# A change to a kernel

A Trainium2 kernel in raw Bass. Each change is traced through the code before it is run; then its result is given, and at the end why.

## The inputs

The reference program's inputs, by name, type and shape:

~~~text
x: float32 [2, 512, 512]
ctx_2048: float32 [2, 1024, 512]
mask_BxS2_bk0: bool [2, 1024]
L0_attn_wq: float32 [512, 2048]
L0_attn_wk: float32 [512, 512]
L0_attn_wv: float32 [512, 128]
L0_attn_wo: float32 [512, 512]
L0_ffn_Wg: float32 [2, 512, 8]
L0_ffn_bg: float32 [2, 8]
L0_ffn_Wup: float32 [6, 512, 256]
L0_ffn_bup: float32 [6, 256]
L0_ffn_Wsw: float32 [6, 256, 256]
L0_ffn_bsw: float32 [6, 256]
L0_ffn_Wdn: float32 [6, 256, 512]
L0_ffn_bdn: float32 [6, 512]
L0_ffn_Wsu: float32 [512, 512]
L0_ffn_bsu: float32 [512]
L0_ffn_Wsa: float32 [256, 256]
L0_ffn_bsa: float32 [256]
L0_ffn_Wsd: float32 [512, 512]
L0_ffn_bsd: float32 [512]
L1_attn_W_Q: float32 [16, 512, 128]
L1_attn_W_K: float32 [16, 512, 128]
L1_attn_W_V: float32 [16, 512, 128]
L1_attn_W_O: float32 [16, 128, 512]
L1_attn_b_Q: float32 [16, 128]
L1_attn_b_K: float32 [16, 128]
L1_attn_b_V: float32 [16, 128]
L1_attn_b_O: float32 [512]
L1_ffn_W1: float32 [7, 512, 512]
L1_ffn_Wg: float32 [7, 512, 512]
L1_ffn_W2: float32 [7, 512, 512]
L1_ffn_Ws1: float32 [512, 512]
L1_ffn_Wsg: float32 [512, 512]
L1_ffn_Ws2: float32 [512, 512]
L1_ffn_gate_w: float32 [512, 7]
L1_ffn_gate_b: float32 [7]
L1_ffn_biases: float32 [7]
~~~

## The kernel

This version passes the check below. Parts that the changes do not touch are left out, as marked.

~~~python
from contextlib import ExitStack
import numpy as np
import concourse.bass as bass
from concourse import mybir
ALU = mybir.AluOpType
ACT = mybir.ActivationFunctionType
AX = mybir.AxisListType
F32 = mybir.dt.float32
F16 = mybir.dt.float16
F32R = mybir.dt.float32r
BF16 = mybir.dt.bfloat16
U8 = mybir.dt.uint8
I32 = mybir.dt.int32
U32 = mybir.dt.uint32
P = 128
B, S, D = 2, 512, 512
NT = B * S // P
KD = D // P
QT = S // P
S2 = 1024
CT = S2 // P
H = 16
DQK = 128
KVH = 4
REP = H // KVH
DV = D // H
WIN, FRONT = 128, 64
NE = 8
E0 = 256
SLOTS = 5
TILES = 30
# ... lines 32 to 34 left out
WS = 2.0 ** 8
PS_ = 2.0 ** 10
# ... lines 37 to 39 left out
def need(engine, sem, value):
    if isinstance(value, int) and value <= 0:
        return
    engine.wait_ge(sem, value)
# ... lines 44 to 52 left out
class Core:
    def __init__(self, nc, ctx, inputs, out):
        self.nc, self.ctx, self.inp, self.out = nc, ctx, inputs, out
        self.n = 0
        self.sems = []
        self.X = self.sb(ctx, "X", [P, NT, D], F32)
        self.XTh = self.sb(ctx, "XTh", [P, KD, B * S], F16)
        self.XTl = self.sb(ctx, "XTl", [P, KD, B * S], F16)
        self.ident = self.sb(ctx, "ident", [P, P], F32)
        self.identb = self.sb(ctx, "identb", [P, P], BF16)
        self.PS = ctx.enter_context(nc.psum_tensor("PS", [P, 8, 512], F32))
# ... lines 64 to 70 stand in the diff
    def sem(self, ctx, name):
        self.n += 1
        if not self.sems:
            ctx.callback(self.free_sems)
        self.sems.append(self.nc.alloc_semaphore(f"{name}_{self.n}"))
        return self.sems[-1]
# ... lines 77 to 80 left out
class Norm:
    LATE = 3
    def __init__(self, c, ctx, ready, banks, to=None, norm=True, X=None, store=False):
        self.c, self.ready, self.banks, self.norm, self.to_dram = c, ready, banks, norm, store
        self.X = c.X if X is None else X
        self.XTh, self.XTl, self.scale = to or (c.XTh, c.XTl, XS)
        self.stats = c.sb(ctx, "stats", [P, NT, 6], F32)
        self.mv = c.sb(ctx, "mv", [P, NT, 2], F32)
        self.veps = c.sb(ctx, "veps", [P, NT], F32)
        self.std = c.sb(ctx, "std", [P, NT], F32)
        self.rstd = c.sb(ctx, "rstd", [P, NT], F32)
        self.stats_done = c.sem(ctx, "stats_done")
        self.mv_done = c.sem(ctx, "mv_done")
        self.veps_done = c.sem(ctx, "veps_done")
        self.std_done = c.sem(ctx, "std_done")
        self.rstd_done = c.sem(ctx, "rstd_done")
        self.normed = c.sem(ctx, "normed")
        self.turned = c.sem(ctx, "turned")
        self.xt_hi = c.sem(ctx, "xt_hi")
        self.xt_lo = c.sem(ctx, "xt_lo")
        self.stored = c.sem(ctx, "stored")
# ... lines 102 to 119 left out
    def bank(self, t):
# ... lines 121 to 135 left out
    def low(self, dve, t):
        part = (slice(None), slice(None), slice(t * P, (t + 1) * P))
        dve.wait_ge(self.xt_hi, t + 1)
        self.c.nc.vector.scalar_tensor_tensor(out=self.XTl[part], in0=self.bank(t).rearrange("p (k q) -> p k q", k=KD),
                                              scalar=self.scale, in1=plain(self.XTh[part]), op0=ALU.mult,
                                              op1=ALU.subtract).then_inc(self.xt_lo, 1)
# ... lines 142 to 159 left out
    def store(self, sp):
        if self.to_dram:
            y = self.c.out.rearrange("(t p) d -> p t d", p=P)
            for t in range(NT):
# ... lines 164 to 170 stand in the diff
        ident_in = c.sem(ctx, "ident_in")
        norm = Norm(c, ctx, lambda t: (x_in[t], 16), (0, 1, 2, 3), norm=False)
        block = ctx.enter_context(nc.Block())
        @block.sync
        def _(sp):
# ... lines 176 to 181 stand in the diff
            for t in range(NT + norm.LATE):
                norm.pe_step(pe, t)
# ... lines 184 to 188 left out
        def _(dve):
            dve.wait_ge(ident_in, 16)
# ... lines 191 to 196 stand in the diff
        self.c, self.W, self.wg, self.bias, self.n, self.top, self.selection_bias = c, W, wg, bias, n, top, selection_bias
        self.XTh, self.XTl, self.xs = xt or (c.XTh, c.XTl, XS)
        part, self.wsc = (F32R, 1.0) if xt else (F16, WS)
        self.w32 = c.sb(ctx, "gate_w32", [P, KD, n], F32)
        self.wh = c.sb(ctx, "gate_wh", [P, KD, n], part)
        self.wl = c.sb(ctx, "gate_wl", [P, KD, n], part)
        self.bb = c.sb(ctx, "gate_bias", [P, n], F32)
        self.sel_b = c.sb(ctx, "gate_selection", [P, n], F32)
        self.below = c.sb(ctx, "below", [P, 8, 8], F32)
# ... lines 206 to 208 left out
        self.gt = c.sb(ctx, "gt", [P, NT, n, n], F32)
        self.eq = c.sb(ctx, "eq", [P, NT, n, n], F32)
# ... lines 211 to 213 left out
        self.gate_in = c.sem(ctx, "gate_in")
        self.gate_parts = c.sem(ctx, "gate_parts")
# ... lines 216 to 223 left out
    def load(self, sp):
        sp.dma_start(self.w32[:], self.wg.rearrange("(k p) n -> p k n", p=P)).then_inc(self.gate_in, 16)
        sp.dma_start(self.bb[:], self.bias.partition_broadcast(P)).then_inc(self.gate_in, 16)
        sp.dma_start(self.below[:], self.c.inp["c_below"].partition_broadcast(P)).then_inc(self.gate_in, 16)
        selection = self.selection_bias if self.selection_bias is not None else self.bias
        sp.dma_start(self.sel_b[:], selection.partition_broadcast(P)).then_inc(self.gate_in, 16)
    def logits(self, pe):
        pe.wait_ge(self.gate_parts, 2)
# ... lines 232 to 244 left out
    def copy(self, act):
        for b in range(B):
            act.wait_ge(self.products_done, b + 1)
            self.c.nc.scalar.activation(self.gT[:, b, :], self.c.PS[0:self.n, 6 + b, :], ACT.Copy,
                                        scale=1.0 / (self.xs * self.wsc)).then_inc(self.copied, 1)
    def exp(self, act):
        act.wait_ge(self.shifted, 1)
        self.c.nc.scalar.activation(self.E[:], self.E[:], ACT.Exp).then_inc(self.exp_done, 1)
    def split(self, dve):
        nc = self.c.nc
        dve.wait_ge(self.gate_in, 64)
        nc.vector.tensor_scalar(self.wh[:], self.w32[:], self.wsc, None, ALU.mult).then_inc(self.gate_parts, 1)
        dve.wait_ge(self.gate_parts, 1)
        nc.vector.scalar_tensor_tensor(out=self.wl[:], in0=self.w32[:], scalar=self.wsc, in1=plain(self.wh[:]),
                                       op0=ALU.mult, op1=ALU.subtract).then_inc(self.gate_parts, 1)
    def choose(self, dve):
        nc, n, W = self.c.nc, self.n, self.W
        G, K, E, gt, eq, rank, m, total = self.G, self.K, self.E, self.gt, self.eq, self.rank, self.m, self.total
        count = [0]
        def link(instruction):
            count[0] += 1
            instruction.then_inc(self.step, 1)
            dve.wait_ge(self.step, count[0])
# ... lines 268 to 274 left out
        nc.vector.tensor_tensor(E[:], G[:], over_e(m), ALU.subtract).then_inc(self.shifted, 1)
# ... lines 276 to 294 left out
        link(nc.vector.scalar_tensor_tensor(out=E[:], in0=rank[:], scalar=float(self.top), in1=E[:],
                                            op0=ALU.is_lt, op1=ALU.mult))
        link(nc.vector.tensor_reduce(total[:], E[:], AX.X, ALU.add))
# ... lines 298 to 349 stand in the diff
                last = products(pe, c.PS[0:self.Q, 6 + b, :], (self.wh[:, k, :], self.wl[:, k, :]),
                                (c.XTh[:, k, tok], c.XTl[:, k, tok]), start=(k == 0), stop=(k == KD - 1))
# ... lines 352 to 359 left out
    def counts(self, pe):
        c, n = self.c, self.Q
        bank = c.PS[:, self.BANK, :]
        flat = self.sel16[:].rearrange("p t e -> p (t e)")
        pe.wait_ge(self.selected, 1)
        pe.matmul(bank[:, self.POS:self.POS + NT * n], self.before[:], flat, start=True, stop=False, skip_group_check=True)
        for s in range(1, NT):
            pe.matmul(bank[:, self.POS + s * n:self.POS + NT * n], self.ones[:], flat[:, 0:(NT - s) * n], start=False,
                      stop=(s == NT - 1), skip_group_check=True)
        for t in range(NT):
# ... lines 370 to 375 stand in the diff
                                    scale=1.0 / (XS * WS)).then_inc(self.copied, 1)
# ... lines 377 to 391 stand in the diff
        dve.wait_ge(self.step, self.links)
# ... lines 393 to 396 left out
    def select(self, dve):
        v, n = self.c.nc.vector, self.Q
        link = lambda i: self.link(dve, i)
        G, K, E, m = self.G, self.K, self.E, self.m
        over = lambda a: a[:].unsqueeze(2).broadcast_to([P, NT, n])
# ... lines 402 to 408 stand in the diff
        v.tensor_tensor(E[:], G[:], over(m), ALU.subtract).then_inc(self.shifted, 1)
# ... lines 410 to 416 left out
        link(v.tensor_tensor(self.eq[:], self.eq[:], below, ALU.mult))
        link(v.tensor_tensor(self.gt[:], self.gt[:], self.eq[:], ALU.add))
# ... lines 419 to 425 stand in the diff
        row = lambda a: a[:].unsqueeze(2).broadcast_to([P, n, n])
        column = lambda a: a[:].unsqueeze(1).broadcast_to([P, n, n])
# ... lines 428 to 438 left out
        one = lambda a: a.unsqueeze(1).broadcast_to([1, n, n])
# ... lines 440 to 451 left out
        for i in range(3):
            a = v.scalar_tensor_tensor(out=self.pick[:, i], in0=self.order[:], scalar=float(i), in1=self.sel[:],
                                       op0=ALU.is_equal, op1=ALU.mult)
        link(a)
# ... lines 456 to 463 stand in the diff
        link(v.tensor_scalar(self.wrap[:], self.q[:], float(SLOTS), -float(SLOTS), ALU.is_ge, ALU.mult))
# ... lines 465 to 469 left out
    def weigh(self, dve):
        v, n, E, m = self.c.nc.vector, self.Q, self.E, self.m
        link = lambda i: self.link(dve, i)
# ... lines 473 to 478 left out
        wide = lambda a: a[:].rearrange("p c t e -> p c (t e)")
        link(v.tensor_tensor(wide(self.picked), wide(self.pick), flat, ALU.mult))
        v.tensor_reduce(self.weight[:], self.picked[:], AX.X, ALU.add).then_inc(self.weighed, 1)
def phase_ffn1(c, W, gate, **end):
# ... lines 483 to 511 stand in the diff
        dram = [c.inp[k] for k in ("ffn1_W1", "ffn1_Wg", "ffn1_W2")]
        XTU = 2
# ... lines 514 to 519 left out
        def split_in(j):
            for first, entry, count in ((0, 2, 5), (17, 7, 1), (25, 8, 1)):
                if first <= j < first + 3 * count:
                    return 3 * entry + j - first
# ... lines 524 to 531 stand in the diff
                    if n == 3:
                        sp.wait_ge(route.ids_done, 1)
# ... lines 534 to 536 left out
                else:
                    src = dram[i][NE - 1].rearrange("(k p) n -> p k n", p=P)
                sp.dma_start(st[:, n % 2], src).then_inc(w_in[n % 2], 16)
# ... lines 540 to 551 stand in the diff
                    limit = pool.value_load(route.bases[0:1, 5 + i:6 + i], min_val=16, max_val=16 * TILES)
                    pool.wait_ge(stored, limit)
                    pool.sem_inc(c.pool_passed, 1)
# ... lines 555 to 565 stand in the diff
                n = before_shared(b * KD + m)
# ... lines 567 to 575 left out
            def shared_down(b, q, slot):
# ... lines 577 to 581 left out
                elif q < 2:
                    pe.wait_ge(added, QT)
                else:
                    pe.wait_ge(added, QT + 3 * NT + q - 1)
                tok = slice(q * P, (q + 1) * P)
                for k in range(KD):
                    last = products(pe, c.PS[:, 6 + t % 2, :], (Gh[:, k, tok], Gl[:, k, tok]),
# ... lines 589 to 598 stand in the diff
                need(pe, gl_done, KD + j)
# ... lines 600 to 625 left out
                last.then_inc(down_done, 1)
# ... lines 627 to 636 stand in the diff
            turn_x(0)
            pe.wait_ge(route.tabled, 2)
            before = None
            for j in range(TILES):
                slot = pe.value_load(route.ring[0:1, j:j + 1], min_val=0, max_val=SLOTS - 1)
                due = pe.value_load(route.due[0:1, j:j + 1], min_val=6, max_val=LOADS)
                pe.wait_ge(w_ready, due)
# ... lines 644 to 649 left out
                before = slot
            last_slot = (ENTRIES - 1) % SLOTS
            pe.wait_ge(w_ready, LOADS)
# ... lines 653 to 659 left out
        def _(act):
            def split_hi(n):
                slot, i = split_at(n)
                act.wait_ge(w_in[n % 2], 16 * (n // 2 + 1))
                nc.scalar.activation(WB[:, slot, 2 * i], st[:, n % 2], ACT.Copy, scale=WS).then_inc(w_hi, 1)
            def silu(n, bank):
                act.wait_ge(up1_done, n + 1)
                need(act, g_done, n)
                nc.scalar.activation(s32[:], c.PS[:, bank, :], ACT.Silu, scale=1.0 / (XS * WS)).then_inc(silu_done, 1)
            def shared_g(b, m):
                n = before_shared(b * KD + m)
                act.wait_ge(g_done, n + 1)
# ... lines 672 to 684 stand in the diff
                nc.scalar.activation(th[:, j % 2], c.PS[:, XTU, :].rearrange("p (k q) -> p k q", k=KD), ACT.Copy,
# ... lines 686 to 694 left out
            def put(j):
                act.wait_ge(down_done, j + 1)
                need(act, stored, 16 * j)
# ... lines 698 to 723 stand in the diff
                n = split_in(j)
# ... lines 725 to 737 left out
        def _(dve):
            def split_lo(n):
                slot, i = split_at(n)
                dve.wait_ge(w_hi, n + 1)
                flat = lambda a: a.rearrange("p k n -> p (k n)")
                nc.vector.scalar_tensor_tensor(out=flat(WB[:, slot, 2 * i + 1]), in0=flat(st[:, n % 2]), scalar=WS,
                                               in1=flat(WB[:, slot, 2 * i]), op0=ALU.mult, op1=ALU.subtract).then_inc(w_ready, 1)
            def g(n, bank):
                dve.wait_ge(up2_done, n + 1)
                dve.wait_ge(silu_done, n + 1)
                need(dve, gl_done, n)
                nc.vector.scalar_tensor_tensor(out=g32[:], in0=c.PS[:, bank, :], scalar=1.0 / WS, in1=s32[:],
                                               op0=ALU.mult, op1=ALU.mult).then_inc(g_done, 1)
            def shared_low(b, m):
                dve.wait_ge(gh_done, before_shared(b * KD + m) + 1)
                nc.vector.tensor_tensor(Gl[:, m, :], g32[:], Gh[:, m, :], ALU.subtract).then_inc(gl_done, 1)
            def x_low(j):
                dve.wait_ge(x_hi, j + 1)
                nc.vector.scalar_tensor_tensor(out=tl[:, j % 2], in0=c.PS[:, XTU, :].rearrange("p (k q) -> p k q", k=KD),
                                               scalar=XS, in1=th[:, j % 2], op0=ALU.mult, op1=ALU.subtract).then_inc(x_lo, 1)
            def g_low(j):
                part = (slice(None), slice(None), slice((j % 2) * P, (j % 2 + 1) * P))
                dve.wait_ge(gh_done, KD + j + 1)
                nc.vector.tensor_tensor(Gl[part], c.PS[:, TG, :].rearrange("p (k q) -> p k q", k=KD), Gh[part],
                                        ALU.subtract).then_inc(gl_done, 1)
            def add_shared(b, q):
# ... lines 764 to 792 stand in the diff
            for q in range(QT):
# ... lines 794 to 803 left out
            dve.wait_ge(route.weighed, 1)
            for t in range(NT):
                add_choice(0, t)
# ... lines 807 to 815 stand in the diff
                    norm.normalize(dve, t - 1)
# ... lines 817 to 821 left out
def phase_ffn0(c, W, gate, src, res, dst, **end):
# ... lines 823 to 825 left out
    with ExitStack() as ctx:
        st = [c.sb(ctx, f"stage{i}", [P, k, n], F32) for i, (k, n) in enumerate([(KD, E0), (M0, E0), (M0, D)])]
        wh = [[c.sb(ctx, f"wh{i}{q}", [P, k, n], F32R) for i, (k, n) in enumerate([(KD, E0), (M0, E0), (M0, D)])] for q in range(2)]
        wl = [[c.sb(ctx, f"wl{i}{q}", [P, k, n], F32R) for i, (k, n) in enumerate([(KD, E0), (M0, E0), (M0, D)])] for q in range(2)]
# ... lines 830 to 841 left out
        gate = Gate(c, ctx, W, *gate, NE, NE - 2, xt=c.wide)
        w_in = [c.sem(ctx, f"w{i}_in") for i in range(3)]
# ... lines 844 to 861 left out
        added = c.sem(ctx, "added")
# ... lines 863 to 865 left out
        parts = [(i, h) for i in range(3) for h in range(2 if i != 1 else 1)]
# ... lines 867 to 875 left out
        def _(sp):
            def load(e):
                for i in range(3):
                    need(sp, w_lo, CH * (e - 1) + LAST[i])
                    sp.dma_start(st[i][:], dram[i][e].rearrange("(k p) n -> p k n", p=P)
                                 if isinstance(e, int) else
                                 dram[i][bass.ds(e, 1)].rearrange("e (k p) n -> p (e k) n", p=P)).then_inc(w_in[i], 16)
# ... lines 883 to 1070 left out
def phase_attn1(c, **end):
    nc = c.nc
    GH = 4
# ... lines 1074 to 1076 left out
    SC = 1.0 / float(np.sqrt(DQK)) / (XS * XS)
    with ExitStack() as ctx:
        sb = lambda name, shape, dt: c.sb(ctx, name, shape, dt)
        sem = lambda name: c.sem(ctx, name)
        st = [sb(f"stage{i}", [P, KD, GH * DQK], F32) for i in range(4)]
        wh = [sb(f"wh{i}", [P, KD, GH * DQK], F16) for i in range(4)]
        wl = [sb(f"wl{i}", [P, KD, GH * DQK], F16) for i in range(4)]
# ... lines 1084 to 1111 left out
        o_done, added = sem("o_done"), sem("added")
# ... lines 1113 to 1117 left out
            def load(g):
                for i in range(4):
                    need(sp, w_lo, 4 * (g - 1) + i + 1)
                    for h in range(GH):
                        cols = slice(h * DQK, (h + 1) * DQK)
                        head = dram[i][GH * g + h] if isinstance(g, int) else dram[i][bass.ds(GH * g + h, 1)]
                        if i < 3:
                            pat = "(k p) e -> p k e" if isinstance(g, int) else "o (k p) e -> p (o k) e"
                            sp.dma_start(st[i][:, :, cols], head.rearrange(pat, p=P)).then_inc(w_in[i], 16)
                        else:
                            pat = "e d -> e d" if isinstance(g, int) else "o e d -> e (o d)"
                            sp.dma_start(st[i][:, h, :], head.rearrange(pat)).then_inc(w_in[i], 16)
# ... lines 1130 to 1299 left out
            def exp(u, uu, qt):
                i = (uu % 2) * QT + qt
                w = (qt + 1) * P
                act.wait_ge(bias_done, QT * u + qt + 1)
                need(act, t_done, QT * (u - 1) + qt + 1)
                nc.scalar.activation(Pr[:, qt, 0:w], c.PS[:, 2 + qt % 2, 0:w], ACT.Exp, bias=nbias[:, i:i + 1],
                                     scale=SC, accum_out=rsum[:, i:i + 1]).then_inc(exp_done, 1)
# ... lines 1307 to 1454 left out
def phase_attn0(c, **end):
# ... lines 1456 to 1458 left out
    SC = 1.0 / float(np.sqrt(DQK)) / (XS * XS)
    NS = 3
    TURNS = [(0, 1), (2,), (3,)]
    NTU = len(TURNS)
    def turn_columns(j):
        first = SO0[TURNS[j][0]]
# ... lines 1465 to 1467 left out
        first = b * (REP + 1)
# ... lines 1469 to 1473 left out
    with ExitStack() as ctx:
        sb = lambda name, shape, dt: c.sb(ctx, name, shape, dt)
        sem = lambda name: c.sem(ctx, name)
# ... lines 1477 to 1480 left out
        wh = sb("wh", [P, KVH, REP + 1, KD, DQK], F16)
        wl = sb("wl", [P, KVH, REP + 1, KD, DQK], F16)
# ... lines 1483 to 1510 left out
        o_done, added = sem("o_done"), sem("added")
        zero = sb("zero", [P, D], F32)
        zeroed, rows_cleared = sem("zeroed"), sem("rows_cleared")
# ... lines 1514 to 1520 left out
        def _(sp):
            def load(g):
                need(sp, w_lo, 10 * g)
                if isinstance(g, int):
                    q, k = c.inp["attn0_wq"][g], c.inp["attn0_wk"][g]
                    pat = "(k p) n -> p k n"
                else:
                    q, k = c.inp["attn0_wq"][bass.ds(g, 1)], c.inp["attn0_wk"][bass.ds(g, 1)]
                    pat = "g (k p) n -> p (g k) n"
                sp.dma_start(wk32[:], k.rearrange(pat, p=P)).then_inc(wk_in, 16)
                sp.dma_start(wq32[:], q.rearrange(pat, p=P)).then_inc(wq_in, 16)
            sp.dma_start(wv32[:], c.inp["attn0_wv"].rearrange("(k p) n -> p k n", p=P)).then_inc(wv_in, 16)
            load(0)
            for to, name in ((rot32, "c_rot"), (cos, "c_cos"), (sin, "c_sin"), (mask32, "c_mask0")):
# ... lines 1535 to 1546 stand in the diff
            nc.gpsimd.memset(zero[:], 0.0).then_inc(zeroed, 1)
            def rotate(g, uu):
                for tl in tiles(uu):
# ... lines 1550 to 1557 left out
                    nc.gpsimd.tensor_tensor(lo, r32[:, q, :], hi, ALU.subtract).then_inc(r_lo, 1)
# ... lines 1559 to 1568 left out
        def _(pe):
# ... lines 1570 to 1589 left out
            def scores(g, uu, qt):
# ... lines 1591 to 1595 left out
                bank = c.PS[:, 2 + qt % 2, :]
# ... lines 1597 to 1604 left out
            def turn(g, uu, j):
# ... lines 1606 to 1608 left out
                first, _ = turn_columns(j)
# ... lines 1610 to 1713 left out
            def exp(u, uu, qt):
                i = (uu % 2) * QT + qt
                w = SP0[qt]
                act.wait_ge(bias_done, QT * u + qt + 1)
                need(act, t_done, NTU * (u - 1) + (1, 1, 2, 3)[qt])
                nc.scalar.activation(Pr[:, qt, 0:w], c.PS[:, 2 + qt % 2, 0:w], ACT.Exp, bias=nbias[:, i:i + 1],
                                     scale=SC, accum_out=rsum[:, i:i + 1]).then_inc(exp_done, 1)
# ... lines 1721 to 1882 left out
def phase_cross0(c, **end):
    nc = c.nc
    SC = 1.0 / float(np.sqrt(D)) / (XS * XS)
    NC = B * CT
    with ExitStack() as ctx:
        sb = lambda name, shape, dt: c.sb(ctx, name, shape, dt)
        sem = lambda name: c.sem(ctx, name)
# ... lines 1890 to 1895 left out
        mrow, ones = sb("mrow", [1, B, S2], BF16), sb("ones", [1, P], BF16)
# ... lines 1897 to 1908 left out
        z_done, added = sem("z_done"), sem("added")
# ... lines 1910 to 1918 left out
            tiles = c.inp["ctx"].rearrange("b (t p) d -> p (b t) d", p=P)
# ... lines 1920 to 2079 left out
def phase_cross1(c, **end):
    nc = c.nc
    SC = 1.0 / float(np.sqrt(DV)) / (XS * XS)
# ... lines 2083 to 2090 left out
    SLOTS = 4
    RING = CT + 4
    ON_POOL = (2, 4, 6, 7)
    with ExitStack() as ctx:
        sb = lambda name, shape, dt: c.sb(ctx, name, shape, dt)
        sem = lambda name: c.sem(ctx, name)
# ... lines 2097 to 2099 left out
        V = sb("V", [P, B * CT, H, VW], F16)
# ... lines 2101 to 2120 left out
        inv_done, z_out, added = sem("inv_done"), sem("z_out"), sem("added")
# ... lines 2122 to 2305 left out
        def _(dve):
# ... lines 2307 to 2323 left out
            def output(n):
                dve.wait_ge(c_done, n + 1)
                need(dve, added, n - 1)
                bank = c.PS[:, 7, 0:QT * (DV + 1)].rearrange("p (q e) -> p q e", q=QT)
# ... lines 2328 to 2365 left out
        c.wide = (c.sb(ctx, "XRh", [P, KD, B * S], F32R), c.sb(ctx, "XRl", [P, KD, B * S], F32R), 1.0)
        first(c.wide)
        Y = c.sb(ctx, "Y", [P, NT, D], F32)
        phase_ffn0(c, W, gate0, c.X, 1.0, Y, norm=False, to=c.wide)
        phase_ffn0(c, W, gate1, c.X, 2.0, c.X, **end)
def decoder(nc, inputs, out, phases):
    ctx = ExitStack()
# ... lines 2373 to 2379 stand in the diff
    lambda c, W: phase_attn0(c),
    lambda c, W: mixture_of_two_rounds(c, W, lambda to: phase_cross0(c, to=to),
# ... lines 2382 to 2388 stand in the diff
    seen = ((j <= i) & (j > i - WIN)) | ((j < FRONT) & (j <= i - WIN))
    window = np.where(seen, 0.0, NEG)
# ... lines 2391 to 2393 left out
    half = np.eye(DQK // 2)
    zero = np.zeros_like(half)
# ... lines 2396 to 2403 stand in the diff
        "c_mask0": np.concatenate([window[q * P:(q + 1) * P, k * P:(k + 1) * P] for q in range(QT) for k in KT0[q]], 1),
        "c_cos": np.concatenate([np.cos(angle)] * 2),
# ... lines 2406 to 2441 left out
def kernel(**inputs):
# ... lines 2443 to 2446 left out
    dram = {
        k: nc.dram_tensor(f"in_{k}", a.shape, mybir.dt.from_np(a.dtype), kind="ExternalInput").ap()
# ... lines 2449 to 2452 left out
    got = run_bass_kernel_spmd(nc, [{f"in_{k}": a for k, a in arrays.items()}], core_ids=[0])
    return got.results[0]["out"].reshape(B, S, D)
~~~

## The check

Each version is built for the chip and then run in the instruction-level simulator with its race detector on. The run must end, and the outputs must be finite and agree with the reference within bounds. A version can fail by a data race, a semaphore race, a deadlock, NaN or inf, wrong values, a read of memory that it has not written, or a refusal by the build. The simulator fills memory that was never written with NaN and refuses most reads of bytes that still belong to an earlier tile.

## Change 1, to the kernel above

~~~diff
--- before.py
+++ after.py
@@ -64,7 +64,8 @@
         self.pool_passed = ctx.enter_context(nc.semaphore("pool_passed"))
         self.act_passed = ctx.enter_context(nc.semaphore("act_passed"))
         self.ctxT = [nc.dram_tensor(f"ctxT_{n}", [B, D, S2], F16, kind="Internal").ap() for n in ("hi", "lo")]
-        self.xg, self.yg = (nc.dram_tensor(n, [TILES * P, D], F32, kind="Internal").ap() for n in ("xg", "yg"))
+        self.rows = nc.dram_tensor("rows", [B * S, D], F32, kind="Internal").ap()
+        self.yg = nc.dram_tensor("yg", [TILES * P, D], F32, kind="Internal").ap()
     def sb(self, ctx, name, shape, dt):
         self.n += 1
         return ctx.enter_context(self.nc.sbuf_tensor(f"{name}_{self.n}", shape, dt))
@@ -164,7 +165,7 @@
                 sp.wait_ge(self.normed, t + 1)
                 sp.dma_start(y[:, t, :], self.X[:, t, :]).then_inc(self.stored, 16)
             sp.wait_ge(self.stored, 16 * NT)
-def phase_load(c):
+def phase_load(c, route):
     nc = c.nc
     with ExitStack() as ctx:
         x_in = [c.sem(ctx, f"x{t}_in") for t in range(NT)]
@@ -176,6 +177,7 @@
             sp.dma_start(c.ident[:], c.inp["c_ident"]).then_inc(ident_in, 16)
             for t in range(NT):
                 sp.dma_start(c.X[:, t, :], c.inp["x"][t * P:(t + 1) * P, :]).then_inc(x_in[t], 16)
+            route.load(sp)
         @block.tensor
         def _(pe):
             pe.wait_ge(ident_in, 16)
@@ -191,6 +193,7 @@
             nc.vector.tensor_copy(c.identb[:], c.ident[:])
             for t in range(NT + norm.LATE):
                 norm.dve_step(dve, t)
+            route.split(dve)
 class Gate:
     BANK = 5
     def __init__(self, c, ctx, W, wg, bias, n, top, selection_bias=None, xt=None):
@@ -298,52 +301,84 @@
         link(nc.vector.reciprocal(m[:], total[:]))
         routed = NE - 2 if self.selection_bias is None else NE - 1
         nc.vector.tensor_tensor(W[:, :, 0:routed], E[:, :, 0:routed], over_e(m, routed), ALU.mult).then_inc(self.chosen, 1)
+class RouterInput:
+    def __init__(self, c, ctx, wg, bias, selection):
+        self.c, self.wg, self.bias, self.selection = c, wg, bias, selection
+        n = NE - 1
+        sb = lambda name, shape, dt=F32: c.sb(ctx, name, shape, dt)
+        self.w32, self.wh, self.wl = sb("route_w32", [P, KD, n]), sb("route_wh", [P, KD, n], F16), sb("route_wl", [P, KD, n], F16)
+        self.bb, self.sel_b = sb("route_bias", [P, n]), sb("route_selection", [P, n])
+        self.below, self.small = sb("route_below", [P, 8, 8]), sb("small", [P, 48 + P])
+        self.before32, self.before, self.ones = sb("before32", [P, P + NT]), sb("before", [P, P], BF16), sb("ones", [P, P], BF16)
+        self.arrived = ctx.enter_context(c.nc.semaphore("route_arrived"))
+        self.parts = ctx.enter_context(c.nc.semaphore("route_parts"))
+    def load(self, sp):
+        c = self.c
+        sp.dma_start(self.w32[:], self.wg.rearrange("(k p) n -> p k n", p=P)).then_inc(self.arrived, 16)
+        sp.dma_start(self.bb[:], self.bias.partition_broadcast(P)).then_inc(self.arrived, 16)
+        sp.dma_start(self.sel_b[:], self.selection.partition_broadcast(P)).then_inc(self.arrived, 16)
+        sp.dma_start(self.below[:], c.inp["c_below"].partition_broadcast(P)).then_inc(self.arrived, 16)
+        sp.dma_start(self.small[:], c.inp["c_small"].partition_broadcast(P)).then_inc(self.arrived, 16)
+        sp.dma_start(self.before32[:], c.inp["c_before"]).then_inc(self.arrived, 16)
+    def split(self, dve):
+        nc = self.c.nc
+        dve.wait_ge(self.arrived, 96)
+        nc.vector.tensor_scalar(self.wh[:], self.w32[:], WS, None, ALU.mult).then_inc(self.parts, 1)
+        dve.wait_ge(self.parts, 1)
+        nc.vector.scalar_tensor_tensor(out=self.wl[:], in0=self.w32[:], scalar=WS, in1=self.wh[:],
+                                       op0=ALU.mult, op1=ALU.subtract).then_inc(self.parts, 1)
+        nc.vector.tensor_copy(self.before[:], self.before32[:, 0:P]).then_inc(self.parts, 1)
+        nc.vector.memset(self.ones[:], 1.0).then_inc(self.parts, 1)
 class Router:
     BANK = 5
     POS = 64
     COUNT = 128
+    IDS = 160
     Q = NE - 1
-    def __init__(self, c, ctx, W, wg, bias, selection):
-        self.c, self.W, self.wg, self.bias, self.selection = c, W, wg, bias, selection
+    def __init__(self, c, ctx, of, scratch):
+        self.c, self.of = c, of
+        self.wh, self.wl, self.bb, self.sel_b, self.below = of.wh, of.wl, of.bb, of.sel_b, of.below
+        self.small, self.before, self.ones = of.small, of.before, of.ones
         n = self.Q
         sb = lambda name, shape, dt=F32: c.sb(ctx, name, shape, dt)
         sem = lambda name: c.sem(ctx, name)
-        self.w32, self.wh, self.wl = sb("gate_w32", [P, KD, n]), sb("gate_wh", [P, KD, n], F16), sb("gate_wl", [P, KD, n], F16)
-        self.bb, self.sel_b = sb("gate_bias", [P, n]), sb("gate_selection", [P, n])
-        self.below, self.small = sb("below", [P, 8, 8]), sb("small", [P, 48])
-        self.before32, self.before, self.ones = sb("before32", [P, P]), sb("before", [P, P], BF16), sb("ones", [P, P], BF16)
         self.gT = sb("gT", [n, B, S])
         self.G, self.K, self.E = sb("G", [P, NT, n]), sb("keys", [P, NT, n]), sb("E", [P, NT, n])
-        self.gt, self.eq = sb("gt", [P, NT, n, n]), sb("eq", [P, NT, n, n])
         self.rank, self.sel, self.sel16 = sb("rank", [P, NT, n]), sb("sel", [P, NT, n]), sb("sel16", [P, NT, n], BF16)
         self.m, self.total = sb("m", [P, NT]), sb("total", [P, NT])
         self.n, self.ce, self.pos7, self.base = sb("n", [P, n]), sb("ce", [P, n]), sb("pos7", [P, n]), sb("base", [P, n])
-        self.ft, self.first, self.eq7, self.bt = sb("ft", [P, n, 8]), sb("first", [P, n, n]), sb("eq7", [P, n, n]), sb("bt", [P, n, n])
         self.slot, self.order = sb("slot", [P, NT, n]), sb("order", [P, NT, n])
-        self.pick, self.picked = sb("pick", [P, 3, NT, n]), sb("picked", [P, 3, NT, n])
-        self.at32, self.at = sb("at32", [P, 3, NT]), sb("at", [P, 3, NT], U32)
+        free = [0]
+        def take(shape):
+            size = int(np.prod(shape))
+            free[0] += size
+            letters = "abcd"[:len(shape)]
+            sizes = {k: v for k, v in zip(letters, shape)}
+            return scratch[:, free[0] - size:free[0]].rearrange(f"p ({' '.join(letters)}) -> p {' '.join(letters)}", **sizes)
+        self.gt, self.eq = take([NT, n, n]), take([NT, n, n])
+        self.ft, self.first, self.eq7, self.bt = take([n, 8]), take([n, n]), take([n, n]), take([n, n])
+        self.pick, self.picked = take([3, NT, n]), take([3, NT, n])
+        self.here32 = take([3 * NT, TILES])
+        self.here = take([3 * NT, TILES // 2]).bitcast(F16)
+        self.row = take([3 * NT, P // 2]).bitcast(F16)
+        self.at32, self.at, self.ati = sb("at32", [P, 3, NT]), sb("at", [P, 3, NT], U32), sb("ati", [P, 3 * NT], I32)
+        self.lowi, self.tilei = sb("lowi", [P, 3 * NT], I32), sb("tilei", [P, 3 * NT], I32)
+        self.low, self.tile = sb("low", [P, 3 * NT]), sb("tile", [P, 3 * NT])
+        self.tokens = sb("tokens", [P, TILES], U32)
         self.weight = sb("weight", [P, 3, NT])
         self.is7, self.by7, self.val7 = sb("is7", [1, n, n]), sb("by7", [1, n, n]), sb("val7", [1, n])
         self.tj, self.q, self.wrap = sb("tj", [1, TILES, n]), sb("q", [1, TILES]), sb("wrap", [1, TILES])
         self.ids, self.bases = sb("ids", [1, n], I32), sb("bases", [1, n], I32)
         self.ring, self.due = sb("ring", [1, TILES], I32), sb("due", [1, TILES], I32)
-        self.gate_in, self.gate_parts = sem("gate_in"), sem("gate_parts")
         self.products_done, self.copied, self.gates = sem("gate_products"), sem("gate_copied"), sem("gates")
         self.step, self.shifted, self.exp_done = sem("route_step"), sem("shifted"), sem("gate_exp")
         self.selected, self.counted = sem("selected"), sem("counted")
+        self.here_done, self.row_done, self.named, self.tokens_done = sem("here_done"), sem("row_done"), sem("named"), sem("tokens_done")
         self.ids_done, self.placed, self.tabled, self.weighed = sem("ids_done"), sem("placed"), sem("tabled"), sem("weighed")
         self.links = 0
-    def load(self, sp):
-        c = self.c
-        sp.dma_start(self.w32[:], self.wg.rearrange("(k p) n -> p k n", p=P)).then_inc(self.gate_in, 16)
-        sp.dma_start(self.bb[:], self.bias.partition_broadcast(P)).then_inc(self.gate_in, 16)
-        sp.dma_start(self.sel_b[:], self.selection.partition_broadcast(P)).then_inc(self.gate_in, 16)
-        sp.dma_start(self.below[:], c.inp["c_below"].partition_broadcast(P)).then_inc(self.gate_in, 16)
-        sp.dma_start(self.small[:], c.inp["c_small"].partition_broadcast(P)).then_inc(self.gate_in, 16)
-        sp.dma_start(self.before32[:], c.inp["c_before"]).then_inc(self.gate_in, 16)
     def logits(self, pe):
         c = self.c
-        pe.wait_ge(self.gate_parts, 2)
+        pe.wait_ge(self.of.parts, 2)
         for b in range(B):
             for k in range(KD):
                 tok = slice(b * S, (b + 1) * S)
@@ -370,6 +405,16 @@
             last = pe.matmul(bank[:, self.COUNT:self.COUNT + n], self.ones[:], flat[:, t * n:(t + 1) * n],
                              start=(t == 0), stop=(t == NT - 1), skip_group_check=True)
         last.then_inc(self.counted, 1)
+    def name_tokens(self, pe):
+        out = self.c.PS[:, self.BANK, self.IDS:self.IDS + TILES]
+        pe.wait_ge(self.here_done, 1)
+        for i in range(3):
+            pe.wait_ge(self.row_done, i + 1)
+            for t in range(NT):
+                n = i * NT + t
+                last = pe.matmul(out, self.row[:, n, :], self.here[:, n, :], start=(n == 0), stop=(n == 3 * NT - 1),
+                                 skip_group_check=True)
+        last.then_inc(self.named, 1)
     def copy(self, act, b):
         act.wait_ge(self.products_done, b + 1)
         self.c.nc.scalar.activation(self.gT[:, b, :], self.c.PS[0:self.Q, 6 + b, :], ACT.Copy,
@@ -377,15 +422,6 @@
     def exp(self, act):
         act.wait_ge(self.shifted, 1)
         self.c.nc.scalar.activation(self.E[:], self.E[:], ACT.Exp).then_inc(self.exp_done, 1)
-    def split(self, dve):
-        nc = self.c.nc
-        dve.wait_ge(self.gate_in, 96)
-        nc.vector.tensor_scalar(self.wh[:], self.w32[:], WS, None, ALU.mult).then_inc(self.gate_parts, 1)
-        dve.wait_ge(self.gate_parts, 1)
-        nc.vector.scalar_tensor_tensor(out=self.wl[:], in0=self.w32[:], scalar=WS, in1=self.wh[:],
-                                       op0=ALU.mult, op1=ALU.subtract).then_inc(self.gate_parts, 1)
-        nc.vector.tensor_copy(self.before[:], self.before32[:]).then_inc(self.gate_parts, 1)
-        nc.vector.memset(self.ones[:], 1.0).then_inc(self.gate_parts, 1)
     def link(self, dve, instruction):
         self.links += 1
         instruction.then_inc(self.step, 1)
@@ -402,7 +438,7 @@
         each = lambda a: a[:].unsqueeze(1).broadcast_to([P, NT, n])
         below = self.below[:, 0:n, 0:n].unsqueeze(1).broadcast_to([P, NT, n, n])
         dve.wait_ge(self.gates, 1)
-        dve.wait_ge(self.gate_parts, 4)
+        dve.wait_ge(self.of.parts, 4)
         logits = self.c.PS[:, self.BANK, 0:64].rearrange("p (t e) -> p t e", e=8)[:, :, 0:n]
         link(v.tensor_tensor(G[:], logits, each(self.bb), ALU.add))
         link(v.tensor_reduce(m[:], G[:], AX.X, ALU.max))
@@ -419,7 +455,7 @@
         link(v.tensor_reduce(self.rank[:], self.gt[:], AX.X, ALU.add))
         v.tensor_scalar(self.sel16[:], self.rank[:], 3.0, None, ALU.is_lt).then_inc(self.selected, 1)
         link(v.tensor_scalar(self.sel[:], self.rank[:], 3.0, None, ALU.is_lt))
-    def place(self, dve):
+    def place(self, dve, between):
         v, n = self.c.nc.vector, self.Q
         link = lambda i: self.link(dve, i)
         bank = self.c.PS[:, self.BANK, :]
@@ -456,8 +492,32 @@
         flat = lambda a: a[:].rearrange("p t e -> p (t e)").unsqueeze(1).broadcast_to([P, 3, NT * n])
         wide = lambda a: a[:].rearrange("p c t e -> p c (t e)")
         link(v.tensor_tensor(wide(self.picked), wide(self.pick), flat(self.slot), ALU.mult))
+        flat3 = self.at32[:].rearrange("p c t -> p (c t)")
         link(v.tensor_reduce(self.at32[:], self.picked[:], AX.X, ALU.add))
+        link(v.tensor_copy(self.ati[:], flat3))
+        v.tensor_scalar(self.tilei[:], self.ati[:], 7, None, ALU.logical_shift_right)
+        link(v.tensor_scalar(self.lowi[:], self.ati[:], P - 1, None, ALU.bitwise_and))
+        v.tensor_copy(self.tile[:], self.tilei[:])
+        link(v.tensor_copy(self.low[:], self.lowi[:]))
+        wide = lambda a, w: a.unsqueeze(2).broadcast_to([P, a.shape[1], w])
+        tiles = self.small[:, 8:8 + TILES].unsqueeze(1).broadcast_to([P, 3 * NT, TILES])
+        between()
+        link(v.tensor_tensor(self.here32[:], wide(self.tile[:], TILES), tiles, ALU.is_equal))
+        token = self.of.before32[:, P:P + NT].unsqueeze(1).unsqueeze(3).broadcast_to([P, 3, NT, TILES])
+        by = lambda a: a[:].rearrange("p (c t) j -> p c t j", c=3)
+        v.tensor_tensor(by(self.here), by(self.here32), token, ALU.mult).then_inc(self.here_done, 1)
+        for i in range(3):
+            some = slice(i * NT, (i + 1) * NT)
+            cells = self.small[:, 48:48 + P].unsqueeze(1).broadcast_to([P, NT, P])
+            v.tensor_tensor(self.row[:, some, :], wide(self.low[:, some], P), cells, ALU.is_equal).then_inc(self.row_done, 1)
+        self.tables(dve, row, column, one, link)
+    def name(self, dve):
+        v, bank = self.c.nc.vector, self.c.PS[:, self.BANK, :]
+        dve.wait_ge(self.named, 1)
+        v.tensor_copy(self.tokens[:], bank[:, self.IDS:self.IDS + TILES]).then_inc(self.tokens_done, 1)
         v.tensor_copy(self.at[:], self.at32[:]).then_inc(self.placed, 1)
+    def tables(self, dve, row, column, one, link):
+        v, n = self.c.nc.vector, self.Q
         tiles = self.small[0:1, 8:8 + TILES].unsqueeze(2).broadcast_to([1, TILES, n])
         link(v.tensor_tensor(self.tj[:], tiles, self.base[0:1, :].unsqueeze(1).broadcast_to([1, TILES, n]), ALU.is_ge))
         link(v.tensor_reduce(self.q[:], self.tj[:], AX.X, ALU.add))
@@ -483,29 +543,30 @@
     nc = c.nc
     ENTRIES = NE + 1
     LOADS = 3 * ENTRIES
-    YB = 8
+    XR = 4
     with ExitStack() as ctx:
         sb = lambda name, shape, dt=F32: c.sb(ctx, name, shape, dt)
         sem = lambda name: c.sem(ctx, name)
         WB = sb("WB", [P, SLOTS, 6, KD, D], F16)
         st = sb("stage", [P, 2, KD, D])
-        yb = st[:].rearrange("p a k n -> p (a k) n")
+        rows_of = lambda slot: WB[:, slot].rearrange("p i k n -> p (i k n)").bitcast(F32).rearrange("p (r d) -> p r d", d=D)
+        yb = [rows_of(4)[:, n, :] for n in range(12)] + [rows_of(0)[:, n, :] for n in range(12)]
         Gh, Gl = sb("Gh", [P, KD, S], F16), sb("Gl", [P, KD, S], F16)
         s32, g32 = sb("s32", [P, S]), sb("g32", [P, S])
-        xg = sb("xg", [P, 2, D])
+        xg = sb("xg", [P, XR, D])
         th, tl = sb("th", [P, 2, KD, P], F16), sb("tl", [P, 2, KD, P], F16)
         yo = sb("yo", [P, D])
-        route = Router(c, ctx, W, *gate)
+        route = Router(c, ctx, gate, WB[:, 4].rearrange("p i k n -> p (i k n)").bitcast(F32))
         w_in = [sem(f"w{i}_in") for i in range(2)]
         w_hi, w_ready = sem("w_hi"), sem("w_ready")
         up1_done, up2_done, silu_done = sem("up1_done"), sem("up2_done"), sem("silu_done")
         g_done, gh_done, gl_done = sem("g_done"), sem("gh_done"), sem("gl_done")
-        scattered = [sem(f"scattered{b}") for b in range(B)]
-        x_in = [sem(f"x{i}_in") for i in range(2)]
+        rows_stored = sem("rows_stored")
+        x_in = [sem(f"x{i}_in") for i in range(XR)]
         x_turned, x_hi, x_lo = sem("x_turned"), sem("x_hi"), sem("x_lo")
         g_turned = sem("g_turned")
         shared_done, down_done, out_done, stored = sem("shared_done"), sem("down_done"), sem("out_done"), sem("tile_stored")
-        got = [sem(f"got{i}") for i in range(YB)]
+        got = [sem(f"got{i}") for i in range(NT)]
         added = sem("added")
         norm = Norm(c, ctx, lambda t: (added, (QT + 2 * NT + t + 1) if t < QT else (QT + 3 * NT + t - QT + 1)), (0, 1), **end)
         block = ctx.enter_context(nc.Block())
@@ -524,8 +585,9 @@
             return None
         @block.sync
         def _(sp):
-            route.load(sp)
             for n in range(LOADS):
+                if n == 2:
+                    sp.dma_start(c.rows.rearrange("(t p) d -> p t d", p=P), c.X[:]).then_inc(rows_stored, 16)
                 e, i = divmod(n, 3)
                 need(sp, w_ready, n - 1)
                 if 1 <= e < NE:
@@ -540,12 +602,14 @@
             norm.store(sp)
         @block.gpsimd
         def _(pool):
+            pool.wait_ge(rows_stored, 16)
+            pool.wait_ge(route.tokens_done, 1)
+            for j in range(TILES):
+                need(pool, x_turned, j - XR + 1)
+                nc.gpsimd.indirect_dma_start(xg[:, j % XR, :], None, c.rows[:],
+                                             bass.IndirectOffsetOnAxis(ap=route.tokens[:, j:j + 1], axis=0)
+                                             ).then_inc(x_in[j % XR], 16)
             pool.wait_ge(route.placed, 1)
-            for t in range(NT):
-                for i in range(3):
-                    nc.gpsimd.indirect_dma_start(c.xg[:], bass.IndirectOffsetOnAxis(ap=route.at[:, i, t:t + 1], axis=0),
-                                                 c.X[:, t, :], None).then_inc(scattered[t // QT], 16)
-            pool.wait_ge(w_ready, LOADS)
             pool.wait_ge(route.tabled, 3)
             for i in range(3):
                 if i < 2:
@@ -555,11 +619,9 @@
                 else:
                     pool.wait_ge(stored, 16 * TILES)
                 for t in range(NT):
-                    n = NT * i + t
-                    need(pool, added, QT + n - YB + 1)
-                    nc.gpsimd.indirect_dma_start(yb[:, n % YB, :], None, c.yg[:],
+                    nc.gpsimd.indirect_dma_start(yb[NT * i + t], None, c.yg[:],
                                                  bass.IndirectOffsetOnAxis(ap=route.at[:, i, t:t + 1], axis=0)
-                                                 ).then_inc(got[n % YB], 16)
+                                                 ).then_inc(got[t], 16)
         @block.tensor
         def _(pe):
             def shared_up(b, m, slot):
@@ -589,10 +651,10 @@
                                     (WB[:, slot, 4, k, :], WB[:, slot, 5, k, :]), start=(k == 0), stop=(k == KD - 1))
                 last.then_inc(shared_done, 1)
             def turn_x(j):
-                pe.wait_ge(x_in[j % 2], 16 * (j // 2 + 1))
+                pe.wait_ge(x_in[j % XR], 16 * (j // XR + 1))
                 need(pe, x_lo, j)
                 for k in range(KD):
-                    last = pe.transpose(c.PS[:, XTU, k * P:(k + 1) * P], xg[:, j % 2, k * P:(k + 1) * P], c.ident[:])
+                    last = pe.transpose(c.PS[:, XTU, k * P:(k + 1) * P], xg[:, j % XR, k * P:(k + 1) * P], c.ident[:])
                 last.then_inc(x_turned, 1)
             def turn_g(j):
                 pe.wait_ge(g_done, KD + j + 1)
@@ -627,10 +689,11 @@
             route.logits(pe)
             pe.wait_ge(w_ready, 2)
             shared_up(0, 0, 0)
+            route.counts(pe)
             shared_up(0, 1, 0)
-            route.counts(pe)
             shared_up(0, 2, 0)
             shared_up(0, 3, 0)
+            route.name_tokens(pe)
             pe.wait_ge(w_ready, 3)
             for q in range(QT):
                 shared_down(0, q, 0)
@@ -672,13 +735,6 @@
                 if b == 1 and m == 0:
                     act.wait_ge(down_done, TILES)
                 nc.scalar.activation(Gh[:, m, :], g32[:], ACT.Copy).then_inc(gh_done, 1)
-            def load(j):
-                if j < 2:
-                    for b in range(B):
-                        act.wait_ge(scattered[b], 16 * 3 * QT)
-                else:
-                    act.wait_ge(x_turned, j - 1)
-                act.dma_start(xg[:, j % 2, :], c.xg[j * P:(j + 1) * P, :]).then_inc(x_in[j % 2], 16)
             def x_high(j):
                 act.wait_ge(x_turned, j + 1)
                 need(act, up2_done, KD + j - 1)
@@ -698,26 +754,22 @@
                 nc.scalar.activation(yo[:], c.PS[:, 4 + j % 2, :], ACT.Copy, scale=1.0 / (XS * WS)).then_inc(out_done, 1)
                 act.wait_ge(out_done, j + 1)
                 act.dma_start(c.yg[j * P:(j + 1) * P, :], yo[:]).then_inc(stored, 16)
+            route.copy(act, 0)
             split_hi(0)
-            for b in range(B):
-                route.copy(act, b)
+            route.copy(act, 1)
             split_hi(1)
+            route.exp(act)
             split_hi(2)
-            route.exp(act)
             for m in range(KD):
                 silu(m, 2 * (m % 2))
                 shared_g(0, m)
             for n in range(3, 6):
                 split_hi(n)
-            load(0)
-            load(1)
             x_high(0)
             for j in range(TILES):
                 silu(KD + j, 0)
                 if j + 1 < TILES:
                     x_high(j + 1)
-                    if j + 2 < TILES:
-                        load(j + 2)
                 if j > 0:
                     put(j - 1)
                 g_high(j)
@@ -764,29 +816,27 @@
                 t = b * QT + q
                 dve.wait_ge(shared_done, t + 1)
                 if b == 0:
-                    dve.wait_ge(scattered[0], 16 * 3 * QT)
+                    dve.wait_ge(rows_stored, 16)
                 else:
                     dve.wait_ge(added, QT + 2 * NT + t + 1)
                 nc.vector.scalar_tensor_tensor(out=c.X[:, t, :], in0=c.PS[:, 6 + t % 2, :], scalar=1.0 / (XS * WS),
                                                in1=c.X[:, t, :], op0=ALU.mult, op1=ALU.add).then_inc(added, 1)
             def add_choice(i, t):
                 n = NT * i + t
-                dve.wait_ge(got[n % YB], 16 * (n // YB + 1))
+                dve.wait_ge(got[t], 16 * (i + 1))
                 if i > 0 or t < QT:
                     dve.wait_ge(added, t + 1 if i == 0 else QT + n - NT + 1)
-                nc.vector.scalar_tensor_tensor(out=c.X[:, t, :], in0=yb[:, n % YB, :], scalar=route.weight[:, i, t:t + 1],
+                nc.vector.scalar_tensor_tensor(out=c.X[:, t, :], in0=yb[n], scalar=route.weight[:, i, t:t + 1],
                                                in1=c.X[:, t, :], op0=ALU.mult, op1=ALU.add).then_inc(added, 1)
-            route.split(dve)
             split_lo(0)
             split_lo(1)
             route.select(dve)
+            route.place(dve, lambda: (g(0, 1), shared_low(0, 0)))
             split_lo(2)
-            g(0, 1)
-            shared_low(0, 0)
-            route.place(dve)
             for m in range(1, KD):
                 g(m, 2 * (m % 2) + 1)
                 shared_low(0, m)
+            route.name(dve)
             route.weigh(dve)
             for n in range(3, 6):
                 split_lo(n)
@@ -807,9 +857,10 @@
             for m in range(KD):
                 g(before_shared(KD + m), 2 * (m % 2) + 1)
                 shared_low(1, m)
-                if m in (1, 2):
-                    for t in range(NT):
-                        add_choice(m, t)
+                for t in range(QT * m, QT * (m + 1) if m < 2 else 0):
+                    add_choice(1, t)
+            for t in range(NT):
+                add_choice(2, t)
             for t in range(QT):
                 norm.moments(dve, t)
                 if t > 0:
@@ -1535,12 +1586,11 @@
                 sp.dma_start(to[:], c.inp[name]).then_inc(const_in, 16)
             sp.dma_start(wo32[:], c.inp["attn0_wo"].rearrange("(k p) n -> p k n", p=P)).then_inc(wo_in, 16)
             sp.wait_ge(zeroed, 1)
-            for rows in (c.xg, c.yg):
-                sp.dma_start(rows.rearrange("(j p) d -> p j d", p=P),
-                             zero[:].unsqueeze(1).broadcast_to([P, TILES, D])).then_inc(rows_cleared, 16)
+            sp.dma_start(c.yg.rearrange("(j p) d -> p j d", p=P),
+                         zero[:].unsqueeze(1).broadcast_to([P, TILES, D])).then_inc(rows_cleared, 16)
             with sp.Fori(1, KVH) as g:
                 load(g)
-            sp.wait_ge(rows_cleared, 32)
+            sp.wait_ge(rows_cleared, 16)
             norm.store(sp)
         @block.gpsimd
         def _(pool):
@@ -2373,7 +2423,8 @@
     with ctx:
         c = Core(nc, ctx, inputs, out)
         W = c.sb(ctx, "W", [P, NT, NE], F32)
-        phase_load(c)
+        c.route = RouterInput(c, ctx, c.inp["gate1_w"], c.inp["gate1_b"], c.inp["gate1_sel"])
+        phase_load(c, c.route)
         for p in phases:
             p(c, W)
 PHASES = [
@@ -2382,7 +2433,7 @@
                                        (c.inp["gate0_w0"], c.inp["gate0_b0"]), (c.inp["gate0_w1"], c.inp["gate0_b1"])),
     lambda c, W: phase_attn1(c),
     lambda c, W: phase_cross1(c),
-    lambda c, W: phase_ffn1(c, W, (c.inp["gate1_w"], c.inp["gate1_b"], c.inp["gate1_sel"]), store=True),
+    lambda c, W: phase_ffn1(c, W, c.route, store=True),
 ]
 def constants():
     i, j = np.arange(S)[:, None], np.arange(S)[None, :]
@@ -2396,8 +2447,8 @@
     out = {
         "c_ident": np.eye(P),
         "c_below": np.tril(np.ones((8, 8)), -1),
-        "c_before": np.triu(np.ones((P, P)), 1),
-        "c_small": np.r_[P * np.arange(8), np.arange(TILES), np.arange(7), np.zeros(3)],
+        "c_before": np.c_[np.triu(np.ones((P, P)), 1), np.arange(P)[:, None] + P * np.arange(NT)],
+        "c_small": np.r_[P * np.arange(8), np.arange(TILES), np.arange(7), np.zeros(3), np.arange(P)],
         "c_tri": causal,
         "c_triT": causal.T,
         "c_comb": np.eye(2 * DV + 1)[:, np.r_[0:DV, 2 * DV]] + np.eye(2 * DV + 1, k=-DV)[:, :DV + 1] * (np.arange(DV + 1) < DV),
~~~

### Trace

1. Hunks in order.
   - Core: DRAM `xg` becomes `rows` [1024, 512]; `yg` stays.
   - `phase_load`: takes `route`, adds six DMAs and the weight split.
   - `RouterInput`: new, holds the gate constants for the whole run.
   - `Router`: temporaries move into `WB[:, 4]`; new `here`, `row`, `tokens`; `name_tokens` writes bank 5, columns 160 to 189.
   - `place`, `name`, `tables`: split and extended on DVE.
   - `phase_ffn1`: `yb` becomes 24 rows in WB slots 4 and 0; `xg` has 4 slots; `got` is one semaphore per t.
   - SP stores X to `rows`; Pool gathers by token; ACT loses `load`; PE, ACT and DVE are reordered.
   - `phase_attn0` clears only `yg`; constants grow.

2. Constants. NT = 8, KD = QT = 4. `c_small` is 8 + 30 + 7 + 3 + 128 = 176 columns, matching 48 + P. `c_before` is 128 + 8 columns, matching `[P, P + NT]`. `arrived` gets six times 16 = 96, and `split` waits 96. `parts` reaches 4, waited as 2 in `logits` and 4 in `select`. Closed.

3. Does the scratch fit? Slot 4 is 6·4·512 F16 = 6144 F32 words. Uses: 392 + 392 + 56 + 49·3 + 168·2 + 720 + 360 + 1536 = 3939. It fits.

4. SBUF in `phase_ffn1`, bytes per partition. WB 122880, stage 16384, Gh/Gl 8192, s32/g32 4096, xg 8192, th/tl 4096, yo 2048: 165888. X, XTh, XTl, both identities and W: 33792, giving 199680. gT 4096, the other Router tensors 4540, RouterInput 112+56+56+28+28+256+704+544+256+256 = 2296, the printed Norm tensors 352: 210964. The Trainium skill's SBUF page gives about 208 KiB usable, 212992. About 1,800 bytes remain; Norm's lines 102 to 119 are left out, so the margin is thin but nothing printed exceeds it. Other phases gain 2296 persistent bytes, and their totals cannot be formed.

5. Token arithmetic. `here` holds p + 128t at the chosen tile, at most 1023, which F16 carries exactly. `row` is 0 or 1. The 24 matmuls `pe.matmul(out, self.row[:, n, :], self.here[:, n, :], start=(n == 0)...)` give [128, 30], cell by tile. A (cell, tile) pair holds at most one token; an empty cell gives 0, a valid row of `rows`. `tilei` and `lowi` are shift and mask of an int32 copy of exact slots. The unlinked `tilei` write precedes the linked `lowi` on the same in-order engine.

6. Bank 5. Does `start=True` spoil POS or COUNT? It clears written bits, not data, and both groups are closed. DVE's uses of those columns come before `here_done` in `place`. Afterwards DVE works on SBUF until `name` waits `named`; the interposed `g(0, 1)` reads bank 1. The first tile's gather follows `tokens_done`, so routed down matmuls into bank 5 follow the copy through `x_in`. Closed.

7. Is there a cycle through `between()`? `g(0, 1)` needs up2 of `shared_up(0, 0, 0)`, which PE issues before `counts`, and `silu(0)`, which ACT issues after `split_hi(2)`. That needs load 2, gated by w_ready 1 from `split_lo(0)`. `route.exp` needs `shifted`, after `split_lo(1)`; ACT issues `split_hi(1)` first. PE's `counts` is ahead of the DVE steps needing it; the tail of `place` needs no `named`. `name` comes after g(3), and PE issues `shared_up(0, 3, 0)` before `name_tokens`. No cycle in the printed lines.

8. Removing ACT's `load` also removed its order before `turn_x(0)`, which writes bank 2. Can ACT still be reading bank 2 for m = 3? `name` follows `g(3, 3)`, which waits silu_done 4; `tokens_done`, then `x_in`, then `turn_x(0)` follow. Closed by that chain.

9. `xg` ring. j = 0 to 3 have no wait; j = 4 waits x_turned 1; j = 15 waits 12; j = 29 waits 26. Each waits until tile j−4 was transposed, itself after `x_in[j % XR]` was full. One DMA per semaphore is in flight. Closed.

10. `rows`. SP stores all of X at n = 2; Pool and `add_shared(0, q)` wait 16. Choice adds follow `got`, which follows Pool's wait. X is not changed under the store, and no read of the old DRAM `xg` is printed.

11. Scratch against weights. Slot 4 is entry 4, n = 12 to 14. Load 12 needs w_ready 11, from `split_lo(10)`, issued on DVE after `weigh`; PE's scratch reads ended before `named`. Closed.

12. `yb` in slots 4 and 0, assuming entry e sits in slot e % 5 as `last_slot` suggests. Choice 0 waits `bases` column 5, the tiles of the first five positions, entries 1 to 5. With each entry holding tiles, PE has finished slots 4 and 0, and those reads waited `w_ready` through `due`. The second shared pass uses slot 3. The removed `w_ready` wait guarded the old staging alias.

13. `got`. Pool issues, for i = 0, 1, 2, `...then_inc(got[t], 16)`, and the old `need(pool, added, QT + n - YB + 1)` is gone. For t = 0: n = 0 goes to yb[0], n = 8 to yb[8], n = 16 to yb[16], all on `got[0]`. Between n = 0 and n = 8 Pool waits only `stored` at the `bases` column 6 limit; before n = 16 only `stored` at 16·30. Does either imply that gather 0 landed? `stored` comes from ACT's `put`: PE down matmul, ACT copy, output DMA. None of these waits `got`.

14. Could DVE supply the missing order? `add_choice(0, t)` is printed after `dve.wait_ge(route.weighed, 1)`, following lines 794 to 803, and its increments go to `added`. Pool no longer waits `added`, so Pool is not held even if the consumer ran early. PE's printed `added` waits concern the shared downs.

15. Consequence: `dve.wait_ge(got[t], 16 * (i + 1))` with i = 0 asks for 16 while gathers n = 0 and n = 8 may both be in flight. The Trainium skill's DMA page says such a DMA is counted by sixteen engine completions, that two DMAs in flight on one semaphore can fill each other's count, and that the same engine or queue does not order completion. Six completions of gather 8 and ten of gather 0 satisfy 16 while part of yb[0] is unwritten. The same holds for 32 against n = 8 and n = 16. The other partial counts in `phase_ffn1`, `w_in`, `x_in` and the output DMAs, are each guarded by a consumer.

16. Remaining places. `add_choice(1, t)` runs for t = 0 to 3 at m = 0 and 4 to 7 at m = 1, then choice 2; the `added` totals of 4, 12, 20 and 28 match the waits. `attn0` clears one DRAM tensor and waits 16. Both close.

17. Weighing: the one unclosed fault is the reuse of `got[t]` by three gathers with no order between completions. The count can be met by different increments; the destinations differ, so the semaphore is the first object to be wrong, and stale bytes would follow from it. The tile-long gap makes actual overlap unlikely, which leaves some room for a pass if a single queue is treated as ordered. The thin SBUF margin ranks behind it. The expectation is a semaphore race on `got`.

Verdict before the run: it fails with a semaphore race (chance of passing: 36 in 100).

### Result

The version failed with a semaphore race.

~~~text
SemaphoreRace: DVE (I-28931) waits for semaphore $143 got0_599 >= 16, which can be met by Pool (I-20998) (incremented it to 16) and also by Pool (I-21033) (incremented it to 32): on hardware the wait may pass after either.
~~~

## Trying a fix

Steps 13 to 15 found this fault. got0_599 is got[0]: DVE (I-28931) waits for 16, while Pool (I-20998) is the gather of n = 0 and Pool (I-21033) that of n = 8. Pool must see the first land before issuing the second; its own wait restores no tie to added.

~~~diff
--- before.py
+++ after.py
@@ -620,4 +620,5 @@
                     pool.wait_ge(stored, 16 * TILES)
                 for t in range(NT):
+                    need(pool, got[t], 16 * i)
                     nc.gpsimd.indirect_dma_start(yb[NT * i + t], None, c.yg[:],
                                                  bass.IndirectOffsetOnAxis(ap=route.at[:, i, t:t + 1], axis=0)
~~~

Each later increment of got[t] is now ordered after the full earlier count, so the DVE waits for 16, 32 and 48 each name one gather. ACT's put guards stored with its own wait in the same way. Pool waits only for gathers already issued, so no cycle arises, and no semaphore or byte is added. What may still show is a fault in the weight slots reused by yb, since that aliasing leans on left-out slot lines. Chance of passing: 77 in 100.

The patched version passed the check.

The run confirms that no semaphore race is left and that the weight slots reused by `yb` pass; the patched version was not run on a chip. The patch cures the fault with no new semaphore. It gives up any overlap of two gathers of one `t`, and Pool's later gathers queue behind its wait. One semaphore per gather, with the DVE wait changed to match, would also serve and keep that overlap.

## Why change 1 failed

For a wait for at least a count, an increment that it did not count is safe when ordered after the wait, or after the increments that the wait counted. Gather 8 had neither order against gather 0.

Before the change, `got[n % YB]` was reused too, but `need(pool, added, QT + n - YB + 1)` held Pool: n = 8 waited for `added` at 5, which is `add_choice(0, 0)`.

On a chip the values could be wrong: the sixteen engines finish independently and can fill each other's count, so `yb[0]` could be read partly written. No chip run shows this.

The trace in hindsight. Steps 13 to 15 decided it.

Step 6 is false in "Afterwards DVE works on SBUF until `name` waits `named`", even with its exception for `g(0, 1)`. Between `place` and `name` DVE also runs `g(m, 2 * (m % 2) + 1)` for m = 1, 2, 3, which read PSUM banks 3, 1 and 3. Bank 5 is still untouched.

Step 15 is false where it says of the output DMAs that they are "guarded by a consumer": ACT's `put` waits `need(act, stored, 16 * j)`, the completion of its own earlier DMAs. That order is sound as well, and it is the kind the patch gives Pool.

Steps 11 and 12 rested on an assumed slot rule, and steps 4 and 14 touched left-out lines. The SBUF sum recounts to 210964; the patched version keeps that layout and built, which settles the space doubt for the build.

To carry over. When a change gives each DMA its own buffer and drops the wait that held the issuer back, check whether the DMAs still share a semaphore: a wait for a partial count is sound only if the next increment is ordered after that wait, or after the increments that it counts.
